# A change to a kernel

A Trainium2 kernel in Tile for eight cores. Each change is traced through the code before it is run; then its result is given, and at the end why.

## The inputs

From the reference program:

~~~python
kernel_name = 'mk_sandwich_d1_jaxref_r4_604cac'
~~~

The reference program's inputs, by name, type and shape, before any split over the cores:

~~~text
L0_attn_x: bfloat16 [8, 512, 256]
L0_attn_log_A_real: bfloat16 [256, 64]
L0_attn_A_imag: bfloat16 [256, 64]
L0_attn_C_re: bfloat16 [256, 64]
L0_attn_C_im: bfloat16 [256, 64]
L0_attn_log_dt: bfloat16 [256]
L0_attn_D: bfloat16 [256]
L0_attn_ln_w: bfloat16 [256]
L0_attn_ln_b: bfloat16 [256]
L0_ffn_ln_g: bfloat16 [256]
L0_ffn_ln_b: bfloat16 [256]
L0_ffn_rW: bfloat16 [256, 8]
L0_ffn_rb: bfloat16 [8]
L0_ffn_W1: bfloat16 [8, 256, 512]
L0_ffn_b1: bfloat16 [8, 512]
L0_ffn_W2: bfloat16 [8, 512, 256]
L0_ffn_b2: bfloat16 [8, 256]
~~~

## The kernel

This version passes the check below.

~~~python
import contextlib
import numpy as np
import ml_dtypes
from concourse import bass, mybir
F32 = mybir.dt.float32
BF16 = mybir.dt.bfloat16
ALU = mybir.AluOpType
ACT = mybir.ActivationFunctionType
GROUPS = [list(range(8))]
CORES = ("core_a", "core_b", "hbm")
EPS = 1e-5
TWO_PI = 2.0 * np.pi
MAGIC = float(1.5 * 2**23)
def input_shard_spec():
    h = (CORES, None)
    return {
        "L0_attn_x": (CORES, None, None),
        "L0_attn_log_A_real": h,
        "L0_attn_A_imag": h,
        "L0_attn_C_re": h,
        "L0_attn_C_im": h,
        "L0_attn_log_dt": (CORES,),
        "L0_attn_D": (CORES,),
    }
def _bf(a):
    return np.ascontiguousarray(a).astype(ml_dtypes.bfloat16)
def _fwd(pos):
    f = np.arange(128)[None, :].astype(np.float64)
    re = np.cos(TWO_PI * f * pos / 256)
    im = -np.sin(TWO_PI * f * pos / 256)
    im[:, 0] = np.cos(np.pi * pos[:, 0])
    return np.concatenate([re, im], axis=1)
def _c0():
    c = np.zeros((128, 84))
    c[:32, 0:32] = np.eye(32)
    c[:, 32:48] = 32.0 * np.arange(16)
    c[:, 48] = 1.0
    c[:, 49:81] = np.arange(32)
    return _bf(c)
def _cdft():
    m = np.arange(128)[:, None].astype(np.float64)
    f = m
    mt = m.T
    g1 = 2 * np.cos(TWO_PI * f * mt / 256) / 256
    g1[0] = 1.0 / 256
    g2 = -g1
    g2[0] = np.cos(np.pi * mt[0]) / 256
    g3 = -2 * np.sin(TWO_PI * f * mt / 256) / 256
    g3[0] = 0
    return _bf(np.concatenate([_fwd(m), g1, g2, g3, np.eye(128)], axis=1))
def _cph():
    b = np.arange(32)[:, None].astype(np.float64)
    c = np.zeros((64, 4, 256))
    for o in range(4):
        c[:32, o] = _fwd(128.0 + 32 * o + b)
        c[32:, o] = _fwd(32.0 * o + b)
    return _bf(c.reshape(64, 1024))
def kernel(tc, ins, outs):
    nc = tc.nc
    V, S, G, T = nc.vector, nc.scalar, nc.gpsimd, nc.tensor
    I = {k.replace("L0_attn_", "a_").replace("L0_ffn_", "f_"): v for k, v in ins.items()}
    out = outs[0]
    c0_d = nc.inline_tensor(_c0(), name="c0t")
    cd_d = nc.inline_tensor(_cdft(), name="cdft")
    cp_d = nc.inline_tensor(_cph(), name="cph")
    with (
        tc.sbuf_pool(name="sb", bufs=1) as sb,
        tc.sbuf_pool(name="wk", bufs=2) as wk,
        tc.psum_pool(name="psA", bufs=3) as psA,
        tc.psum_pool(name="psB", bufs=2) as psB,
        tc.psum_pool(name="psC", bufs=2) as psC,
        tc.psum_pool(name="psY", bufs=1) as psY,
    ):
        def pa(shape, dt=F32, name="pa"):
            return psA.tile(shape, dt, name=name, tag="A")
        def pb(shape, dt=F32, name="pb"):
            return psB.tile(shape, dt, name=name, tag="B")
        def py(shape, dt=F32, name="py"):
            return psY.tile(shape, dt, name=name, tag="Y")
        def pc(shape, dt=F32, name="pc"):
            return psC.tile(shape, dt, name=name, tag="C")
        def st(shape, dt=F32, name="t"):
            return sb.tile(shape, dt, name=name, tag=name)
        prm = [st([32, 64], BF16, f"prm{i}") for i in range(4)]
        c0 = st([128, 84], BF16, "c0")
        ldt = st([128, 16], BF16, "ldt")
        x = st([128, 4, 256], BF16, "x")
        dd = st([64, 32], BF16, "dd")
        cd = st([128, 768], BF16, "cd")
        cp = st([64, 4, 256], BF16, "cp")
        nc.gpsimd.dma_start(
            out=ldt[:], in_=I["a_log_dt"][:].rearrange("(g d) -> g d", g=2).unsqueeze(1).to_broadcast([2, 64, 16])
        )
        nc.sync.dma_start(out=prm[0][:], in_=I["a_log_A_real"][:, :])
        nc.scalar.dma_start(out=c0[:], in_=c0_d[:, :])
        nc.sync.dma_start(out=prm[1][:], in_=I["a_A_imag"][:, :])
        nc.sync.dma_start(out=prm[2][:], in_=I["a_C_re"][:, :])
        nc.sync.dma_start(out=prm[3][:], in_=I["a_C_im"][:, :])
        nc.gpsimd.dma_start(out=x[:], in_=I["a_x"][0].rearrange("(c p) h -> p c h", p=128))
        nc.sync.dma_start(out=cd[:], in_=cd_d[:, :])
        nc.sync.dma_start(out=cp[:], in_=cp_d[:, :].rearrange("p (o f) -> p o f", o=4))
        nc.sync.dma_start(out=dd[32:33, :], in_=I["a_D"][:].unsqueeze(0))
        lnw = st([128, 256], BF16, "lnw")
        lnb = st([128, 256], BF16, "lnb")
        nc.sync.dma_start(out=lnw[:], in_=I["a_ln_w"][:].partition_broadcast(128))
        nc.sync.dma_start(out=lnb[:], in_=I["a_ln_b"][:].partition_broadcast(128))
        bt = st([36, 128], BF16, "bt")
        nc.sync.dma_start(out=bt[0:32, :], in_=I["f_b1"][:, :].rearrange("e (j p) -> (e j) p", p=128))
        nc.sync.dma_start(out=bt[32:34, :], in_=I["f_ln_g"][:].rearrange("(k p) -> k p", p=128))
        nc.sync.dma_start(out=bt[34:36, :], in_=I["f_ln_b"][:].rearrange("(k p) -> k p", p=128))
        b2 = st([8, 256], BF16, "b2")
        nc.sync.dma_start(out=b2[:], in_=I["f_b2"][:, :])
        rw = st([128, 2, 8], BF16, "rw")
        nc.sync.dma_start(out=rw[:], in_=I["f_rW"][:, :].rearrange("(k p) e -> p k e", p=128))
        rb = st([128, 8], BF16, "rb")
        nc.sync.dma_start(out=rb[:], in_=I["f_rb"][:].partition_broadcast(128))
        w = st([128, 8, 2048], BF16, "w")
        w1 = w[:, :, 0:1024].rearrange("p e (k f) -> p e k f", k=2)
        w2 = w[:, :, 1024:2048].rearrange("p e (j h) -> p e j h", j=4)
        first = 5
        def weights(lo, hi):
            for e in range(lo, hi):
                nc.sync.dma_start(out=w1[:, e], in_=I["f_W1"][e].rearrange("(k p) f -> p k f", p=128))
                nc.sync.dma_start(out=w2[:, e], in_=I["f_W2"][e].rearrange("(j p) h -> p j h", p=128))
        weights(0, first)
        id32 = c0[0:32, 0:32]
        fa = cd[:, 0:256]
        g1, g2, g3, ident = (cd[:, 256 + 128 * i : 384 + 128 * i] for i in range(4))
        halfpi = st([128, 1], name="halfpi")
        V.memset(halfpi[:], TWO_PI / 4)
        mhalf = st([128, 4], name="mhalf")
        V.memset(mhalf[:], -0.5)
        dum = st([128, 4], name="dum")
        order = contextlib.ExitStack()
        ET = mybir.EngineType
        pool_order = contextlib.ExitStack()
        pool_order.enter_context(tc.manual_schedule(engines={ET.Pool}))
        order.enter_context(tc.manual_schedule(engines={ET.DVE, ET.Activation}))
        S.activation(dum[:, 0:1], halfpi[:], ACT.Exp)
        def warm(k, after=None):
            with tc.issue_after(after.ins) if after is not None else contextlib.nullcontext():
                p = pa([128, 256], name="warm")
                for _ in range(k):
                    mm = T.matmul(p[:], lhsT=cd[:, 0:128], rhs=cd[:, 0:256], start=True, stop=True)
            return mm
        def stats(src, name, n):
            mv = st([128, n, 2], name=name + "mv")
            for i in range(n):
                s6 = wk.tile([128, 6], F32, name=name + "s6", tag="s6", bufs=8)
                V.bn_stats(s6[:], src(i))
                V.bn_aggr(mv[:, i, :], s6[:])
            return mv
        last_pow = [None]
        def rsq(mv, name, n, scale=1.0, eps=EPS):
            r = st([128, n], name=name + "r")
            ve = st([128, n], name=name + "ve")
            V.tensor_scalar(ve[:], mv[:, :, 1], scale, eps, ALU.mult, ALU.add)
            last_pow[0] = G.tensor_tensor(r[:], ve[:], mhalf[:, 0:n], ALU.pow)
            return r
        pT = pc([128, 4, 16], name="pT")
        pT2 = pc([128, 4, 16], name="pT2")
        for i in range(4):
            for g in range(2):
                T.matmul(
                    (pT if i < 2 else pT2)[64 * g : 64 * g + 64, i, :],
                    lhsT=prm[i][:],
                    rhs=id32[:, 16 * g : 16 * g + 16],
                    start=True,
                    stop=True,
                )
        dt = st([128, 16], name="dt")
        S.activation(dt[:], ldt[:], ACT.Exp)
        ea = st([128, 16], name="ea")
        S.activation(ea[:], pT[:, 0, :], ACT.Exp)
        u = st([128, 16], name="u")
        V.scalar_tensor_tensor(u[:], pT[:, 1, :], 1.0 / TWO_PI, dt[:], ALU.mult, ALU.mult)
        dre = st([128, 16], name="dre")
        V.scalar_tensor_tensor(dre[:], ea[:], -1.0, dt[:], ALU.mult, ALU.mult)
        warm(34)
        lo, hi = slice(0, 17), slice(17, 49)
        def outer(eng, dst, src, part):
            n = part.stop - part.start
            eng.tensor_tensor(
                dst[:, :, part],
                src[:].unsqueeze(2).to_broadcast([128, 16, n]),
                c0[:, 32 + part.start : 32 + part.stop].unsqueeze(1).to_broadcast([128, 16, n]),
                ALU.mult,
            )
        t = st([128, 16, 49], name="tph")
        ra = st([128, 16, 49], name="ra")
        E = st([128, 16, 49], name="E")
        rr = st([128, 16, 49], name="rr")
        f = st([128, 16, 49], name="f")
        af = st([128, 16, 49], name="af")
        cs = st([128, 2, 16, 49], name="cs")
        outer(G, ra, dre, hi)
        outer(V, ra, dre, lo)
        S.activation(E[:, :, lo], ra[:, :, lo], ACT.Exp)
        S.activation(E[:, :, hi], ra[:, :, hi], ACT.Exp)
        for part in (lo, hi):
            outer(V, t, u, part)
        c4 = st([128, 3, 16], name="c4")
        V.tensor_copy(c4[:, 0, :], pT[:, 1, :])
        V.tensor_copy(c4[:, 1:3, :], pT2[:, 2:4, :])
        aimc, cr, ci = (c4[:, i, :] for i in range(3))
        for part in (lo, hi):
            V.tensor_scalar(rr[:, :, part], t[:, :, part], MAGIC, None, ALU.add)
        for part in (lo, hi):
            V.scalar_tensor_tensor(f[:, :, part], rr[:, :, part], MAGIC, t[:, :, part], ALU.subtract, ALU.subtract)
        for part in (lo, hi):
            V.scalar_tensor_tensor(af[:, :, part], f[:, :, part], -1.0, f[:, :, part], ALU.mult, ALU.max)
        turn = -TWO_PI * (1 - 1e-6)
        for part in (lo, hi):
            S.activation(cs[:, 1, :, part], f[:, :, part], ACT.Sin, scale=turn)
            S.activation(cs[:, 0, :, part], af[:, :, part], ACT.Sin, bias=halfpi[:], scale=turn)
        S.activation(dum[:, 2:3], cs[:, 0, 0, 48:49], ACT.Gelu)
        a2 = st([128, 2, 16], name="a2")
        G.tensor_tensor(a2[:, 0, :], ea[:], ea[:], ALU.mult)
        G.tensor_tensor(a2[:, 1, :], aimc, aimc, ALU.mult)
        q = st([128, 4, 16], name="q")
        G.tensor_tensor(q[:, 0, :], ci, aimc, ALU.mult)
        G.tensor_tensor(q[:, 1, :], cr, ea[:], ALU.mult)
        G.tensor_tensor(q[:, 2, :], ci, ea[:], ALU.mult)
        G.tensor_tensor(q[:, 3, :], cr, aimc, ALU.mult)
        den = st([128, 16], name="den")
        G.tensor_tensor(den[:], a2[:, 0, :], a2[:, 1, :], ALU.add)
        qq = st([128, 2, 16], name="qq")
        G.tensor_tensor(qq[:, 0, :], q[:, 0, :], q[:, 1, :], ALU.subtract)
        G.tensor_tensor(qq[:, 1, :], q[:, 2, :], q[:, 3, :], ALU.add)
        mv1 = st([128, 4, 2], name="mv1")
        def xstats(cs_):
            for c in cs_:
                s6 = wk.tile([128, 6], F32, name="s6", tag="s6", bufs=8)
                V.bn_stats(s6[:], x[:, c, :])
                V.bn_aggr(mv1[:, c, :], s6[:])
        inv = st([128, 16], name="inv")
        V.reciprocal(inv[:], den[:])
        qr = st([128, 16], name="qr")
        V.scalar_tensor_tensor(qr[:], qq[:, 0, :], 2.0, inv[:], ALU.mult, ALU.mult)
        qi = st([128, 16], name="qi")
        V.scalar_tensor_tensor(qi[:], qq[:, 1, :], -2.0, inv[:], ALU.mult, ALU.mult)
        ecs = st([128, 2, 16, 17], name="ecs")
        R = st([128, 2, 16, 2, 32], BF16, "R")
        for c in (1, 0):
            V.tensor_tensor(ecs[:, c], cs[:, c, :, lo], E[:, :, lo], ALU.mult)
        for c in (1, 0):
            G.tensor_tensor(R[:, c, :, 0], cs[:, c, :, hi], E[:, :, hi], ALU.mult)
            S.copy(R[:, c, :, 1], R[:, c, :, 0])
        nr = ecs[:, 0, :, 16:17].rearrange("p h o -> p (h o)")
        ni = ecs[:, 1, :, 16:17].rearrange("p h o -> p (h o)")
        al = st([128, 4, 16], name="al")
        V.tensor_tensor(al[:, 1, :], ni, qi[:], ALU.mult)
        V.tensor_tensor(al[:, 3, :], ni, qr[:], ALU.mult)
        V.scalar_tensor_tensor(al[:, 0, :], nr, 1.0, qr[:], ALU.subtract, ALU.mult)
        V.scalar_tensor_tensor(al[:, 2, :], nr, 1.0, qi[:], ALU.subtract, ALU.mult)
        ab = st([128, 2, 16], name="ab")
        V.tensor_tensor(ab[:, 0, :], al[:, 0, :], al[:, 1, :], ALU.subtract)
        V.tensor_tensor(ab[:, 1, :], al[:, 2, :], al[:, 3, :], ALU.add)
        m1 = st([128, 2, 16, 16], name="m1")
        m2 = st([128, 2, 16, 16], name="m2")
        for i, m in enumerate((m1, m2)):
            V.tensor_tensor(
                m[:], ecs[:, :, :, 0:16], ab[:, i, :].unsqueeze(1).unsqueeze(3).to_broadcast([128, 2, 16, 16]), ALU.mult
            )
        L = st([128, 2, 16, 16], BF16, "L")
        V.tensor_tensor(L[:, 0], m1[:, 0], m2[:, 1], ALU.subtract)
        V.scalar_tensor_tensor(L[:, 1], m1[:, 1], -1.0, m2[:, 0], ALU.mult, ALU.subtract)
        dd1 = st([64, 32], BF16, "dd1")
        G.tensor_scalar(dd1[32:33, :], dd[32:33, :], 1.0, None, ALU.add)
        kb = st([64, 16, 32], BF16, "kb")
        G.memset(kb[0:32, 0:4, :], 0.0)
        x1 = st([128, 4, 256], BF16, "x1")
        def xnorm(cs_):
            for c in cs_:
                V.tensor_scalar(x1[:, c, :], x[:, c, :], mv1[:, c, 0:1], r1[:, c : c + 1], ALU.subtract, ALU.mult)
        for g in range(2):
            pk = pc([64, 16, 16], name="pk")
            rows = slice(64 * g, 64 * g + 64)
            for h in range(16):
                for c in range(2):
                    T.matmul(
                        pk[:, h, :],
                        lhsT=R[rows, c, h].rearrange("p g b -> p (g b)"),
                        rhs=L[rows, c, h, :],
                        start=(c == 0),
                        stop=(c == 1),
                    )
            xstats((2 * g, 2 * g + 1))
            hs = slice(16 * g, 16 * g + 16)
            V.tensor_copy(kb[0:32, 4:16, hs], pk[0:32, :, 0:12].rearrange("p h a -> p a h"))
            S.copy(kb[32:64, :, hs], pk[32:64].rearrange("p h a -> p a h"))
        pf = [pc([128, 128], name=f"pf{c}") for c in range(2)]
        for c in range(2):
            for o in range(4):
                T.matmul(
                    pf[c][:],
                    lhsT=cp[:, o, c * 128 : c * 128 + 128],
                    rhs=kb[:, o : o + 13 : 4, :],
                    start=(o == 0),
                    stop=False,
                    skip_group_check=True,
                )
            T.matmul(
                pf[c][:, 0:32],
                lhsT=cp[32:33, 0, c * 128 : c * 128 + 128],
                rhs=dd1[32:33, :],
                start=False,
                stop=True,
                skip_group_check=True,
            )
        xf = st([128, 3, 4, 256], BF16, "xf")
        def spectrum(half):
            hs = slice(2 * half, 2 * half + 2)
            for c in range(2):
                p = pc([128, 2, 256], name="pxf")
                T.matmul(p[:], lhsT=fa[:, c * 128 : c * 128 + 128], rhs=x1[:, hs, :], start=True, stop=True)
                S.copy(xf[:, c, hs, :], p[:])
            G.tensor_copy(xf[:, 2, hs, :], xf[:, 0, hs, :])
        ks = st([128, 2, 128], BF16, "ks")
        r1 = rsq(mv1, "n1", 4)
        xnorm((0, 1))
        V.tensor_copy(ks[:, 0], pf[0][:])
        S.copy(ks[:, 1], pf[1][:])
        xnorm((2, 3))
        kall = st([128, 8, 256], BF16, "kall")
        with tc.collective(replica_groups=GROUPS, shared_outs=[kall[:]], sems=1) as cc:
            (recv,) = cc.sems
            inc = cc.remote_dma_broadcast_einops(
                kall[:], ks[:].rearrange("p c n -> p (c n)"), remote_sem=recv, repeat="R p f -> S p R f"
            )
            cc.wait_inc(recv, inc, acquire=[kall[:]])
        spectrum(0)
        spectrum(1)
        S.copy(w[0:1, first:8, 0:2048:1024], kall[0:1, 0 : 8 - first, 0:2])
        weights(first, 8)
        pbt = pa([128, 36], name="pbt")
        T.matmul(pbt[:], lhsT=bt[:], rhs=ident[0:36, 0:36], start=True, stop=True)
        cols = st([128, 36], name="cols")
        S.copy(cols[:], pbt[:])
        kv = kall[:].rearrange("p r (c d h) -> p c d r h", c=2, d=4)
        x2 = st([128, 4, 256], F32, "x2")
        acc = st([128, 4, 256], F32, "acc")
        inverse = ((g1, g2), (g3, g3))
        def conv(c0_, n, bank=py):
            ybox = []
            def yt():
                if not ybox:
                    ybox.append(bank([128, n, 256], name="y"))
                return ybox[0]
            last = c0_ + n - 1
            steps, psteps = [], []
            def products(d, w, c, pr, lo, k):
                (G if d >= 2 else V).tensor_tensor(
                    pr[:, c].rearrange("p n (r h) -> p n r h", r=8),
                    xf[:, w + c, lo : lo + k, :].rearrange("p n (r h) -> p n r h", r=8),
                    kv[:, c, d].unsqueeze(1).to_broadcast([128, k, 8, 32]),
                    ALU.mult,
                )
            def pair(d, w, pr, lo):
                (G if d >= 2 else V).tensor_tensor(
                    pr[:, :, 0].rearrange("p c (r h) -> p c r h", r=8),
                    xf[:, w : w + 2, lo, :].rearrange("p c (r h) -> p c r h", r=8),
                    kv[:, :, d],
                    ALU.mult,
                )
            def invert(d, w, c, pr, k):
                last_inv[0] = T.matmul(
                    yt()[:, n - k : n, :],
                    lhsT=inverse[w][c],
                    rhs=pr[:, c],
                    start=(d == 0 and w == 0 and c == 0),
                    stop=(d == last and w == 1 and c == 1),
                    skip_group_check=True,
                )
            def step(d, w, c, box):
                put = deferred.append if d >= 2 else lambda f: f()
                lo = max(c0_ - d, 0)
                k = last - d - lo + 1
                if c == 0:
                    box.append(wk.tile([128, 2, k, 256], BF16, name="pr", tag=f"pr{k}{d >= 2}", bufs=6))
                pr = box[0]
                if k == 1:
                    if c == 0:
                        pair(d, w, pr, lo)
                        for c_ in range(2):
                            put(lambda c_=c_: invert(d, w, c_, pr, k))
                else:
                    products(d, w, c, pr, lo, k)
                    put(lambda: invert(d, w, c, pr, k))
            for d in range(last + 1):
                k = last - d - max(c0_ - d, 0) + 1
                for w in range(2):
                    box = []
                    for c in range(2 if k > 1 else 1):
                        (psteps if d >= 2 else steps).append(lambda d=d, w=w, c=c, box=box: step(d, w, c, box))
            return yt, steps, psteps
        pending = []
        later, starts, weights_of = {}, {}, {}
        ppending, deferred = [], []
        last_inv = [None]
        def pfill(k):
            for _ in range(min(k, len(ppending))):
                ppending.pop(0)()
        def fill(k):
            for _ in range(min(k, len(pending))):
                pending.pop(0)()
        def chain(c0_, n, yt, nm, zT, z_lo=0):
            def moments(src, what):
                mv = st([128, n, 2], name=nm + what + "mv")
                s6 = [wk.tile([128, 6], F32, name=nm + "s6", tag="s6", bufs=8) for _ in range(n)]
                for i in range(n):
                    V.bn_stats(s6[i][:], src(i))
                yield
                for i in range(n):
                    V.bn_aggr(mv[:, i, :], s6[i][:])
                return mv
            y = yt()
            mv2 = yield from moments(lambda i: y[:, i, :], "n2")
            r2 = rsq(mv2, nm + "n2", n)
            yield
            tt = st([128, n, 256], F32, nm + "tt")
            for i in range(n):
                V.scalar_tensor_tensor(tt[:, i, :], y[:, i, :], mv2[:, i, 0:1], lnw[:], ALU.subtract, ALU.mult)
            yield
            for i in range(n):
                V.scalar_tensor_tensor(tt[:, i, :], tt[:, i, :], r2[:, i : i + 1], lnb[:], ALU.mult, ALU.add)
            yield
            mv3 = yield from moments(lambda i: tt[:, i, :], "n3")
            r3 = rsq(mv3, nm + "n3", n)
            yield
            xs = st([128, n, 256], F32, nm + "xs")
            for i in range(n):
                V.scalar_tensor_tensor(xs[:, i, :], tt[:, i, :], r3[:, i : i + 1], x[:, c0_ + i, :], ALU.mult, ALU.add)
            yield
            mv4 = yield from moments(lambda i: xs[:, i, :], "n4")
            r4b = rsq(mv4, nm + "n4b", n, 1.0 + EPS, EPS * EPS)
            yield
            z0 = st([128, n, 256], BF16, nm + "z0")
            for i in range(n):
                V.tensor_scalar(z0[:, i, :], xs[:, i, :], mv4[:, i, 0:1], r4b[:, i : i + 1], ALU.subtract, ALU.mult)
            for k in range(2):
                pz = pc([128, n * 128], BF16, name="pz")
                for i in range(n):
                    T.transpose(pz[:, i * 128 : i * 128 + 128], z0[:, i, k * 128 : k * 128 + 128], ident)
                S.activation(
                    zT[:, k, z_lo : z_lo + n * 128],
                    pz[:],
                    ACT.Identity,
                    bias=cols[:, 34 + k : 35 + k],
                    scale=cols[:, 32 + k : 33 + k],
                )
            yield
            r4 = rsq(mv4, nm + "n4", n)
            def start():
                for i in range(n):
                    G.tensor_scalar(
                        acc[:, c0_ + i, :], xs[:, i, :], mv4[:, i, 0:1], r4[:, i : i + 1], ALU.subtract, ALU.mult
                    )
            def residual():
                c3 = st([128, n], name=nm + "c3")
                G.tensor_tensor(c3[:], mv3[:, :, 0], r3[:], ALU.mult)
                for i in range(n):
                    G.tensor_scalar(x2[:, c0_ + i, :], xs[:, i, :], c3[:, i : i + 1], None, ALU.subtract)
            later[nm] = residual
            starts[nm] = start
            yield
        def router(c0_, n, zT, z_lo, nm):
            pl = pc([128, n, 8], name="pl")
            for i in range(n):
                for k in range(2):
                    T.matmul(
                        pl[:, i, :],
                        lhsT=zT[:, k, z_lo + i * 128 : z_lo + i * 128 + 128],
                        rhs=rw[:, k, :],
                        start=(k == 0),
                        stop=(k == 1),
                    )
            sp = [128, n, 8]
            lg = st(sp, name=nm + "lg")
            V.tensor_tensor(lg[:], pl[:], rb[:].unsqueeze(1).to_broadcast(sp), ALU.add)
            mx = st(sp, name=nm + "mx")
            for i in range(n):
                V.max(mx[:, i, :], lg[:, i, :])
            sh = st(sp, name=nm + "sh")
            V.tensor_tensor(sh[:], lg[:], mx[:, :, 0:1].to_broadcast(sp), ALU.subtract)
            th = st(sp, name=nm + "th")
            S.activation(th[:], sh[:], ACT.Tanh, scale=0.5)
            yield
            om = st(sp, name=nm + "om")
            V.tensor_scalar(om[:], th[:], -1.0, 1.0, ALU.mult, ALU.add)
            V.reciprocal(om[:], om[:])
            ex = st(sp, name=nm + "ex")
            em = st(sp, name=nm + "em")
            Z = st([128, n], name=nm + "Z")
            s2 = st([128, n], name=nm + "s2")
            for i in range(n):
                V.scalar_tensor_tensor(ex[:, i], th[:, i], 1.0, om[:, i], ALU.add, ALU.mult, accum_out=Z[:, i : i + 1])
            for i in range(n):
                V.scalar_tensor_tensor(
                    em[:, i], lg[:, i], mx[:, i, 1:2], ex[:, i], ALU.is_ge, ALU.mult, accum_out=s2[:, i : i + 1]
                )
            yield
            dn = st([128, n], name=nm + "dn")
            V.scalar_tensor_tensor(dn[:], Z[:], 1e-8, s2[:], ALU.mult, ALU.max)
            V.reciprocal(dn[:], dn[:])
            wt = st(sp, name=nm + "wt")
            V.tensor_tensor(wt[:], em[:], dn[:].unsqueeze(2).to_broadcast(sp), ALU.mult)
            weights_of[nm] = wt
            yield
        def bias2(c0_, n, wt, nm):
            for k in range(c0_, c0_ + n):
                if f"p{k}" in later:
                    later[f"p{k}"]()
            wtb = st([128, n, 8], BF16, nm + "wtb")
            V.tensor_copy(wtb[:], wt[:])
            pw = pc([8, n * 128], BF16, name="pw")
            for i in range(n):
                T.transpose(pw[:, i * 128 : i * 128 + 128], wtb[:, i, :], ident)
            wT = st([8, n * 128], BF16, nm + "wT")
            V.tensor_copy(wT[:], pw[:])
            pq = pc([128, n, 256], name="pq")
            for i in range(n):
                T.matmul(pq[:, i, :], lhsT=wT[:, i * 128 : i * 128 + 128], rhs=b2[:], start=True, stop=True)
            hs = slice(c0_, c0_ + n)
            V.tensor_tensor(acc[:, hs, :], acc[:, hs, :], pq[:], ALU.add)
        last_hidden = [None]
        def hidden(e, zT, lo=0, hi=256, hid=None):
            if hid is None:
                hid = wk.tile([128, 4, 256], BF16, name="hid", tag="hid", bufs=8)
            for j in range(4):
                ph = pa([128, 256], name="ph")[:, 0 : hi - lo]
                for k in range(2):
                    last_hidden[0] = T.matmul(
                        ph, lhsT=w1[:, e, k, j * 128 : j * 128 + 128], rhs=zT[:, k, lo:hi], start=(k == 0), stop=(k == 1)
                    )
                S.activation(hid[:, j, lo:hi], ph, ACT.Gelu, bias=cols[:, e * 4 + j : e * 4 + j + 1])
            return hid
        def hidden1(e, zT, lo, hid=None):
            if hid is None:
                hid = wk.tile([128, 4, 256], BF16, name="hid", tag="hid", bufs=8)
            ph = pa([128, 4, 128], name="ph1")
            T.matmul(
                ph[:],
                lhsT=bt[0:32, :],
                rhs=id32[:, 4 * e : 4 * e + 4].unsqueeze(2).to_broadcast([32, 4, 128]),
                start=True,
                stop=False,
                skip_group_check=True,
            )
            for j in range(4):
                for k in range(2):
                    last_hidden[0] = T.matmul(
                        ph[:, j],
                        lhsT=w1[:, e, k, j * 128 : j * 128 + 128],
                        rhs=zT[:, k, lo : lo + 128],
                        start=False,
                        stop=(k == 1),
                        skip_group_check=True,
                    )
            S.activation(hid[:, :, lo : lo + 128], ph[:], ACT.Gelu)
            return hid
        def project(c0_, i, e, hid, wt, late=False, side=None):
            po = pa([128, 256], name="po") if late else pb([128, 256], name="po")
            for j in range(4):
                mm = T.matmul(po[:], lhsT=hid[:, j, i * 128 : i * 128 + 128], rhs=w2[:, e, j, :], start=(j == 0), stop=(j == 3))
            we = wt[:, i, e : e + 1]
            if side is None:
                a = acc[:, c0_ + i, :]
                V.scalar_tensor_tensor(a, po[:], we, a, ALU.mult, ALU.add)
            elif side == 0:
                S.activation(accB[:], po[:], ACT.Identity, scale=we)
            else:
                tmp = wk.tile([128, 256], F32, name="tmp", tag="tmp", bufs=2)
                S.activation(tmp[:], po[:], ACT.Identity, scale=we)
                G.tensor_tensor(accB[:], accB[:], tmp[:], ALU.add)
            return mm
        accB = st([128, 256], F32, "accB")
        ov = out[:, :, :].rearrange("b (c p) h -> p b c h", p=128)
        every = [st([128, 8, n * 256], BF16, f"every{i}") for i, n in enumerate((2, 1, 1))]
        parts = ((slice(0, 128),), (slice(0, 128),), (slice(0, 64), slice(64, 128)))
        def finish(i, c0_, n):
            nm = f"c{c0_}"
            mv5 = stats(lambda k: acc[:, c0_ + k, :], nm + "n5", n)
            r5 = rsq(mv5, nm + "n5", n)
            for k in range(n):
                a = acc[:, c0_ + k, :]
                V.tensor_scalar(a, a, mv5[:, k, 0:1], None, ALU.subtract)
            yield
            fin = st([128, n, 256], BF16, nm + "fin")
            for k in range(n):
                c = c0_ + k
                V.scalar_tensor_tensor(fin[:, k], acc[:, c, :], r5[:, k : k + 1], x2[:, c, :], ALU.mult, ALU.add)
            ev = every[i]
            sems = cc.sems[i : i + len(parts[i])]
            incs = [
                cc.remote_dma_broadcast_einops(
                    ev[rows], fin[rows].rearrange("p c h -> p (c h)"), remote_sem=recv, repeat="R p f -> S p R f"
                )
                for rows, recv in zip(parts[i], sems)
            ]
            for rows, recv, inc, queue in zip(parts[i], sems, incs, (nc.sync, nc.scalar)):
                cc.wait_inc(recv, inc, acquire=[ev[rows]])
                evv = ev[rows].rearrange("p b (c h) -> p b c h", c=n)
                for k in range(n):
                    queue.dma_start(out=ov[rows, :, c0_ + k], in_=evv[:, :, k])
            yield
        zA = st([128, 2, 256], BF16, "zA")
        zB = st([128, 2, 256], BF16, "zB")
        y, steps, _ = conv(0, 1)
        for f_ in steps:
            f_()
        y1, steps1, _ = conv(1, 1, pb)
        y2, steps, ppending = conv(2, 2)
        chains = {"a": chain(0, 1, y, "p0", zA), "b": chain(1, 1, y1, "p1", zA, 128)}
        def interleave(turns):
            for turn in turns:
                if turn in chains:
                    next(chains[turn], None)
                elif turn == "c":
                    steps1.pop(0)()
                elif turn == "y":
                    steps.pop(0)()
                elif turn == "p":
                    ppending.pop(0)()
                elif turn == "r":
                    next(route)
                elif turn == "0":
                    starts["p0"]()
                else:
                    warm(25, last_inv[0])
        route = router(0, 1, zA, 0, "r0")
        interleave("cccaapa" "cwaaa" "bbpababab" "bpa" "ybbb" "ra0b" "ryryybp")
        starts["p1"]()
        interleave("p" * len(ppending))
        order.close()
        cc = order.enter_context(
            tc.collective(replica_groups=GROUPS, shared_outs=[ev[:] for ev in every], sems=4)
        )
        wt0 = weights_of["r0"]
        hids = [hidden(e, zA, 0, 128) for e in range(2)]
        for _ in router(1, 1, zA, 128, "r1"):
            pass
        wt1 = weights_of["r1"]
        early = 2
        for e in range(early):
            project(0, 0, e, hids[e], wt0)
        for e in range(early):
            hidden(e, zA, 128, 256, hids[e])
        interleave("y" * len(steps))
        def both(e):
            project(0, 0, e, hids[e], wt0)
            project(1, 0, e, hids[e][:, :, 128:256], wt1)
        for e in range(early):
            project(1, 0, e, hids[e][:, :, 128:256], wt1)
        for e in range(early, 8):
            hids.append(hidden(e, zA))
            if e == 3:
                with tc.issue_after(last_hidden[0].ins):
                    for f_ in deferred:
                        f_()
                for _ in chain(2, 2, y2, "p2", zB):
                    pass
                starts["p2"]()
            both(e)
        bias2(0, 1, wt0, "r0")
        bias2(1, 1, wt1, "r1")
        for _ in router(2, 2, zB, 0, "r2"):
            pass
        wt1 = weights_of["r2"]
        with tc.manual_schedule(engines={ET.DVE}):
            fin0 = finish(0, 0, 2)
            next(fin0)
            hids = [hidden(0, zB)]
            project(2, 0, 0, hids[0], wt1)
            next(fin0)
            for e in range(1, 8):
                hids.append(hidden(e, zB))
                project(2, 0, e, hids[e], wt1)
                if e == 3:
                    bias2(2, 2, wt1, "r2")
            fin2 = finish(1, 2, 1)
            project(2, 1, 0, hids[0], wt1, True)
            next(fin2)
            project(2, 1, 1, hids[1], wt1, False, 0)
            project(2, 1, 2, hids[2], wt1, True)
            project(2, 1, 3, hids[3], wt1, False, 1)
            next(fin2)
            project(2, 1, 4, hids[4], wt1, True)
            project(2, 1, 5, hids[5], wt1, True, 2)
            project(2, 1, 6, hids[6], wt1, False)
            V.tensor_tensor(acc[:, 3, :], acc[:, 3, :], accB[:], ALU.add)
            project(2, 1, 7, hids[7], wt1, True)
            for _ in finish(2, 3, 1):
                pass
        order.close()
        pool_order.close()
~~~

## The check

Each version is built for the chip and then run in the instruction-level simulator with its race detector on. The run must end, and the outputs must be finite and agree with the reference within bounds. A version can fail by a data race, a semaphore race, a deadlock, NaN or inf, wrong values, a read of memory that it has not written, or a refusal by the build. The simulator fills memory that was never written with NaN and refuses most reads of bytes that still belong to an earlier tile. Tile gives a tile its slot at its first write; tiles of one tag take their slots in the order in which the code first writes them, while other ready work may be reordered; a deadlock over slots is found when the kernel is built.

## Change 1, to the kernel above

~~~diff
--- before.py
+++ after.py
@@ -240,12 +240,11 @@
         qi = st([128, 16], name="qi")
         V.scalar_tensor_tensor(qi[:], qq[:, 1, :], -2.0, inv[:], ALU.mult, ALU.mult)
         ecs = st([128, 2, 16, 17], name="ecs")
-        R = st([128, 2, 16, 2, 32], BF16, "R")
+        R = st([128, 2, 16, 32], BF16, "R")
         for c in (1, 0):
             V.tensor_tensor(ecs[:, c], cs[:, c, :, lo], E[:, :, lo], ALU.mult)
         for c in (1, 0):
-            G.tensor_tensor(R[:, c, :, 0], cs[:, c, :, hi], E[:, :, hi], ALU.mult)
-            S.copy(R[:, c, :, 1], R[:, c, :, 0])
+            G.tensor_tensor(R[:, c], cs[:, c, :, hi], E[:, :, hi], ALU.mult)
         nr = ecs[:, 0, :, 16:17].rearrange("p h o -> p (h o)")
         ni = ecs[:, 1, :, 16:17].rearrange("p h o -> p (h o)")
         al = st([128, 4, 16], name="al")
@@ -272,23 +271,32 @@
         x1 = st([128, 4, 256], BF16, "x1")
         def xnorm(cs_):
             for c in cs_:
-                V.tensor_scalar(x1[:, c, :], x[:, c, :], mv1[:, c, 0:1], r1[:, c : c + 1], ALU.subtract, ALU.mult)
-        for g in range(2):
-            pk = pc([64, 16, 16], name="pk")
-            rows = slice(64 * g, 64 * g + 64)
-            for h in range(16):
+                V.tensor_scalar(
+                    x1[:, c, :], x[:, c, :], mv1[:, c, 0:1], r1[c // 2][:, c % 2 : c % 2 + 1], ALU.subtract, ALU.mult
+                )
+        pk = [pc([64, 16, 16], name=f"pk{g}") for g in range(2)]
+        for h in range(16):
+            for g in range(2):
+                rows = slice(64 * g, 64 * g + 64)
                 for c in range(2):
                     T.matmul(
-                        pk[:, h, :],
-                        lhsT=R[rows, c, h].rearrange("p g b -> p (g b)"),
+                        pk[g][:, h, :],
+                        lhsT=R[rows, c, h].unsqueeze(1).to_broadcast([64, 2, 32]),
                         rhs=L[rows, c, h, :],
                         start=(c == 0),
                         stop=(c == 1),
                     )
-            xstats((2 * g, 2 * g + 1))
+        r1 = {}
+        def r1s(half):
+            cs_ = slice(2 * half, 2 * half + 2)
+            r1[half] = rsq(mv1[:, cs_], f"n1{half}", 2)
+        xstats((0, 1))
+        r1s(0)
+        for g in range(2):
             hs = slice(16 * g, 16 * g + 16)
-            V.tensor_copy(kb[0:32, 4:16, hs], pk[0:32, :, 0:12].rearrange("p h a -> p a h"))
-            S.copy(kb[32:64, :, hs], pk[32:64].rearrange("p h a -> p a h"))
+            V.tensor_copy(kb[0:32, 4:16, hs], pk[g][0:32, :, 0:12].rearrange("p h a -> p a h"))
+            hs = slice(16 - 16 * g, 32 - 16 * g)
+            S.copy(kb[32:64, :, hs], pk[1 - g][32:64].rearrange("p h a -> p a h"))
         pf = [pc([128, 128], name=f"pf{c}") for c in range(2)]
         for c in range(2):
             for o in range(4):
@@ -317,11 +325,10 @@
                 S.copy(xf[:, c, hs, :], p[:])
             G.tensor_copy(xf[:, 2, hs, :], xf[:, 0, hs, :])
         ks = st([128, 2, 128], BF16, "ks")
-        r1 = rsq(mv1, "n1", 4)
         xnorm((0, 1))
         V.tensor_copy(ks[:, 0], pf[0][:])
         S.copy(ks[:, 1], pf[1][:])
-        xnorm((2, 3))
+        xstats((2, 3))
         kall = st([128, 8, 256], BF16, "kall")
         with tc.collective(replica_groups=GROUPS, shared_outs=[kall[:]], sems=1) as cc:
             (recv,) = cc.sems
@@ -330,6 +337,8 @@
             )
             cc.wait_inc(recv, inc, acquire=[kall[:]])
         spectrum(0)
+        r1s(1)
+        xnorm((2, 3))
         spectrum(1)
         S.copy(w[0:1, first:8, 0:2048:1024], kall[0:1, 0 : 8 - first, 0:2])
         weights(first, 8)
~~~

### Trace

1. Hunks in order.
 - Hunk 1: `R` shrinks from `[128, 2, 16, 2, 32]` to `[128, 2, 16, 32]` BF16. The Pool product now writes `R[:, c]`, and two ScalarE copies vanish.
 - Hunk 2: `xnorm` indexes `r1[c // 2][:, c % 2 : c % 2 + 1]`. Two `pk` tiles (tag C, 2 slots) are filled in an interleaved h/g loop with a broadcast `lhsT`. `r1` becomes a dict filled by `r1s`. `xstats((0, 1))` and `r1s(0)` precede the kb copies, and the ScalarE copies take `pk[1 - g]`.
 - Hunk 3: the 4-wide `rsq` is removed, and `xstats((2, 3))` takes the place of `xnorm((2, 3))`.
 - Hunk 4: `r1s(1)` and `xnorm((2, 3))` move between `spectrum(0)` and `spectrum(1)`.

2. Does the narrower `R` receive every byte before it is read? `G.tensor_tensor(R[:, c], cs[:, c, :, hi], E[:, :, hi], ALU.mult)` has output [128,16,32], and `hi` is 17..49, so both inputs are [128,16,32]. Trips c=1 and c=0 fill both planes on all 128 partitions. The operands are all SBUF, as Pool requires. The removed ScalarE copies only wrote the duplicate, which no longer exists, and the only readers of `R` are the pk matmuls. Tile makes those wait on the Pool writes.

3. Is the new `lhsT` equal to the old one? Formerly `R[rows, c, h]` was [64,2,32], flattened to 64 columns with column b equal to column 32+b. Now `R[rows, c, h]` is [64,32], `unsqueeze(1)` gives [64,1,32], and the broadcast gives [64,2,32], again 64 columns of b, b. The output `pk[g][:, h, :]` is 64 partitions by 16 columns, and K is 64. The step-0 dim is a free dim; the partition dim still steps one row. The Trainium skill describes an operand as one start address with step and count pairs, the partitions coming from dim 0 alone, so this pattern is expressible. Multi-dim and step-0 matmul operands appear already on the moving side: `id32[...].unsqueeze(2).to_broadcast([32, 4, 128])`. Whether the builder insists on a two-dim stationary operand is not printed. Nothing shown refuses it, and this remains a small doubt.

4. Do the interleaved matmuls collide in PSUM? At h=0 the order is g0c0, g0c1, g1c0, g1c1. For g=0 the operands sit on partitions 0..63, and for g=1 on 64..127, so two row tiles can run at once, both into output partitions 0..63. The Trainium skill's PSUM page says that different row tiles must not write one bank at the same time. Each pk tile is 16·16·4 = 1024 bytes padded to a full bank, and `pk = [pc(...) for g in range(2)]` makes two live tiles, so the banks differ. The pools use 3+2+2+1 = 8 banks, which fits exactly.

5. Does a start flag spoil a partial sum? Within `pk[0]`, h=0 starts with c=0 and ends with c=1 before h=1 starts in the same bank. At h=7 and h=15 the same holds. The g=1 matmuls in between clear only the other bank's bits. A later start leaves the completed h columns' data in place, since only bits are cleared. The sums are the old ones.

6. Can the two C slots deadlock? The earlier tenants are `pT` and `pT2`. Their readers are `ea`, `u` and the `c4` copies, all issued before the pk matmuls and depending on none of them. `pk[0]` is first written at h=0 g=0 and `pk[1]` at h=0 g=1, so both hold slots. Next `pf[0]` and `pf[1]` need them back. The pk readers are two VectorE and two ScalarE copies, none of which needs `pf`. VectorE has `xstats((0, 1))` and `r1s(0)` ahead of its copies; those need only `x` and `mhalf`, and VectorE itself does not wait for the pow there. The slots free.

7. Do the crossed kb copies land right? Trip g=0: VectorE takes `pk[0]` rows 0:32 into columns 0:16. ScalarE uses `slice(16, 32)` and `pk[1]` rows 32:64. Trip g=1: VectorE takes `pk[1]` into 16:32, while ScalarE uses `slice(0, 16)` and `pk[0]`. Each source meets its own head range, all four blocks are written, and `G.memset(kb[0:32, 0:4, :], 0.0)` supplies the rest. Paired reads are in different banks, and a drift of one engine still touches only quadrant 0 against quadrant 1, with Tile serialising same-bank pairs as well.

8. Names and shapes in `rsq`: `mv1[:, cs_]` is [128,2,2], `mv[:, :, 1]` is [128,2], and `mhalf[:, 0:2]` matches. The tags are `n10r`, `n10ve`, `n11r` and `n11ve`; no other name collides. `r1[0]` exists before `xnorm((0, 1))`, which uses keys 0 and columns 0, 1. `r1[1]` is set by `r1s(1)` before `xnorm((2, 3))`, which reads `mv1` chunks 2 and 3 written by `xstats((2, 3))`. A partial index followed by further indexing is already used for `hids[e][:, :, 128:256]`.

9. Could the fixed orders of VectorE, ScalarE and Pool now wait in a ring?
 - VectorE: xnorm 0/1, `ks[:, 0]` copy, xstats 2/3, `n11ve`, xnorm 2/3.
 - ScalarE: `ks[:, 1]` copy, two xf copies of half 0, then two of half 1.
 - Pool: pow n10, xf copy of half 0, pow n11, xf copy of half 1, leaving the collective to step 10.

 Pow n11 stands behind the half-0 xf copy, which needs ScalarE's c=0 copy, the pxf matmul and x1 chunks 0/1. Those were issued earlier on VectorE and need only pow n10. xnorm 2/3 waits for pow n11 and feeds half 1 only. No backward edge appears.

10. Where does the collective sit? `r1s(1)` now follows `cc.wait_inc(recv, inc, acquire=[kall[:]])`. The engine that carries this wait is not shown. Even if it were Pool or VectorE, the broadcast sends `ks`, made from `pf` before it on every core, and none of the moved work feeds `ks`. So for this broadcast peers never wait on `r1s(1)`. The semaphore and its increment are unchanged.

11. Is any chunk of `x1` read early? `spectrum(0)` reads `x1[:, 0:2, :]` after xnorm 0/1. `spectrum(1)` reads 2:4 after xnorm 2/3 in code order, so Tile sees the write first. The s6 tiles rotate through 8 buffers in the same order 0,1,2,3. SBUF falls by 2048 bytes for `R`, against two extra small tiles.

12. Weighing: the values, slots, banks and queue orders all hold. The riskiest new access is the broadcast stationary read `R[rows, c, h].unsqueeze(1).to_broadcast([64, 2, 32])`, closed as to values by the full write `G.tensor_tensor(R[:, c], ...)`. The two-row-tile overlap is closed by the separate `pk{g}` tiles. A builder refusal of that operand is the only remaining risk. The version is forecast to pass.

Verdict before the run: it passes the check (chance of passing: 87 in 100).

### Result

The version was refused by the build.

~~~text
AssertionError: matmul: the stationary operand (lhsT) lowers to [[1024, 64], [0, 2], [1, 32]], which must be a [K, M] pattern with exactly one free dimension (got 3 dims including the partition dim); slice or rearrange lhsT so its free dims merge (the compiler back end: "RHS AP can only have one free dimension")
~~~

## Trying a fix

Step 3 of the trace left this open as a small doubt. The refused pattern [[1024, 64], [0, 2], [1, 32]] is its broadcast of `R[rows, c, h]`: 1024 is the narrowed row 2·16·32, and steps 0 and 1 cannot merge into one free dimension. Stored adjacently, the 64 columns form one free dimension; Pool's product can write both copies.

~~~diff
--- before.py
+++ after.py
@@ -241,9 +241,14 @@
         V.scalar_tensor_tensor(qi[:], qq[:, 1, :], -2.0, inv[:], ALU.mult, ALU.mult)
         ecs = st([128, 2, 16, 17], name="ecs")
-        R = st([128, 2, 16, 32], BF16, "R")
+        R = st([128, 2, 16, 2, 32], BF16, "R")
         for c in (1, 0):
             V.tensor_tensor(ecs[:, c], cs[:, c, :, lo], E[:, :, lo], ALU.mult)
         for c in (1, 0):
-            G.tensor_tensor(R[:, c], cs[:, c, :, hi], E[:, :, hi], ALU.mult)
+            G.tensor_tensor(
+                R[:, c],
+                cs[:, c, :, hi].unsqueeze(2).to_broadcast([128, 16, 2, 32]),
+                E[:, :, hi].unsqueeze(2).to_broadcast([128, 16, 2, 32]),
+                ALU.mult,
+            )
         nr = ecs[:, 0, :, 16:17].rearrange("p h o -> p (h o)")
         ni = ecs[:, 1, :, 16:17].rearrange("p h o -> p (h o)")
@@ -282,5 +287,5 @@
                     T.matmul(
                         pk[g][:, h, :],
-                        lhsT=R[rows, c, h].unsqueeze(1).to_broadcast([64, 2, 32]),
+                        lhsT=R[rows, c, h].rearrange("p g b -> p (g b)"),
                         rhs=L[rows, c, h, :],
                         start=(c == 0),
~~~

The stationary operand is again 64 adjacent columns, as in the passing kernel, and both halves hold the same product. The ScalarE copies stay removed. The Pool operands gain a step-0 dimension, a form `products` already uses on Pool with `kv`. `R` returns to its old 4096 bytes per partition, which fitted before. What remains is a second fault hidden by the refusal, in the interleaved `pk` tiles or the split `rsq`; both look sound. Chance of passing: 90 in 100.

The patched version passed the check.

The run confirms that 64 adjacent stored columns satisfy the build and that the rest of the change passes with them; the patched version was not run on a chip. The patch cures the fault for the check. It gives up the narrower `R`, 2048 bytes per partition, and Pool now computes each product twice, while the ScalarE copies stay removed. The same Pool result could also be stored by two products, into `R[:, c, :, 0]` and `R[:, c, :, 1]`.

## Why change 1 failed

The rule that decides the case comes from the message: the stationary operand must be a [K, M] pattern "with exactly one free dimension". Two free dims with counts above 1 merge only when the outer step equals the inner step times the inner count, and a broadcast's outer step of 0 never does so here. Before the change the second copy was stored right after the first, so `rearrange("p g b -> p (g b)")` gave one run of step 1.

On a chip. The build refuses this version, so no program exists and nothing reaches a chip.

The trace in hindsight. Step 3 went wrong. It found the right operand and even derived the values "b, b", but let it through as a small doubt, because a step-0 free dim is expressible and because `id32[...].unsqueeze(2).to_broadcast([32, 4, 128])` already stands in the kernel. That operand is `rhs`, the moving side, and shows nothing about the stationary one. The SBUF page's account of step and count pairs is about operands in general, so it could not vouch for what the build accepts as a stationary operand.

The printed code gave a hint: the original spent two ScalarE copies to duplicate `R` and then flattened it, and the other `lhsT` operands are plain slices with one free dim. Asking whether the two free dims could merge would have shown the odd one out, though the rule itself came with the message. Step 12 named a refusal of this operand as the only remaining risk, and the verdict still gave 87. The run of the patched version found no fault in the rest of the change, as the trace had forecast.

To carry over. When a change gives a matmul's `lhsT` a new access pattern, by a broadcast in place of a stored copy or in any other way, write out the step and count pairs and check that the free dims merge into one; a broadcast accepted as `rhs` does not vouch for `lhsT`.
